# Limiting how many x-load DMAs the sync queue keeps in flight

A Trainium2 kernel in raw Bass, reviewed for correctness before it was run.

## The reference

~~~python
import numpy as np
import jax
import jax.numpy as jnp
def _softmax(x, axis=-1):
    return jax.nn.softmax(x, axis=axis)
def _gelu(x):
    return jax.nn.gelu(x, approximate=True)
def _silu(x):
    return jax.nn.silu(x)
def _sigmoid(x):
    return jax.nn.sigmoid(x)
def _layernorm(x, axis=-1, eps=1e-05):
    m = jnp.mean(x, axis=axis, keepdims=True)
    v = jnp.var(x, axis=axis, keepdims=True)
    return (x - m) / jnp.sqrt(v + eps)
def _scatter_add(tgt, idx, src, axis=0):
    return tgt.at[idx].add(src)
def _segment_sum(src, seg, n):
    return jax.ops.segment_sum(src, seg, n)
kernel_name = 'mk_conv_seq_d2_conv_nchw16_r2_356d16'
def setup_inputs(seed: int=0):
    np.random.seed(seed)
    _w = jnp.asarray
    def _rec_inputs():
        import jax
        import jax.numpy as jnp
        _gk = jax.random.key(seed)
        x = -7.109e-05 + 0.9999 * jax.random.normal(jax.random.fold_in(_gk, 1), (1, 16, 1024, 1024), jnp.float32)
        return x
    x = _rec_inputs()
    def _L0_conv_setup():
        import jax, jax.numpy as jnp
        import numpy as np
        EPS = 1e-06
        key = jax.random.key(seed)
        k0, k1, k2 = jax.random.split(key, 3)
        B, H, S, MW = (1, 16, 1024, 32)
        x = jax.random.normal(k0, (B, H, S, S), dtype=jnp.float32)
        W1 = jax.random.normal(k1, (1, MW), dtype=jnp.float32)
        b1 = jnp.zeros((MW,), dtype=jnp.float32)
        W2 = jax.random.normal(k2, (MW, H), dtype=jnp.float32) * (1.0 / np.sqrt(MW))
        b2 = jnp.zeros((H,), dtype=jnp.float32)
        c = jnp.float32(0.1)
        L_multiplier = jnp.float32(1.0)
        init_L = jnp.float32(512.0)
        return {'x': x, 'W1': W1, 'b1': b1, 'W2': W2, 'b2': b2, 'c': c, 'L_multiplier': L_multiplier, 'init_L': init_L}
    _L0_conv_all = _L0_conv_setup()
    _L0_conv_in = {k: v for k, v in _L0_conv_all.items() if k in ('W1', 'b1', 'W2', 'b2', 'c', 'L_multiplier', 'init_L')}
    del _L0_conv_all
    def _L1_conv_setup():
        import jax, jax.numpy as jnp
        import numpy as np
        B, N, T, S = (1, 16, 1024, 1024)
        G, I = (1, 2)
        M = N // G
        key = jax.random.key(seed)
        ks = jax.random.split(key, 8)
        return {'inputs': jax.random.normal(ks[0], (B, N, T, S), dtype=jnp.float32), 'qw1': jax.random.normal(ks[1], (B, T, G, I, M), dtype=jnp.float32) * 0.05, 'qw2': jax.random.normal(ks[2], (B, T, G, I, M), dtype=jnp.float32) * 0.05, 'kw1': jax.random.normal(ks[3], (B, S, G, I, M), dtype=jnp.float32) * 0.05, 'kw2': jax.random.normal(ks[4], (B, S, G, I, M), dtype=jnp.float32) * 0.05, 'qdd': jax.random.normal(ks[5], (B, T, G, M), dtype=jnp.float32) * 0.05, 'kdd': jax.random.normal(ks[6], (B, S, G, M), dtype=jnp.float32) * 0.05, 'w': jax.random.normal(ks[7], (G, M, M), dtype=jnp.float32) * 0.02}
    _L1_conv_all = _L1_conv_setup()
    _L1_conv_in = {k: v for k, v in _L1_conv_all.items() if k in ('qw1', 'qw2', 'kw1', 'kw2', 'qdd', 'kdd', 'w')}
    del _L1_conv_all
    return {'x': x, 'L0_conv_W1': _L0_conv_in['W1'], 'L0_conv_b1': _L0_conv_in['b1'], 'L0_conv_W2': _L0_conv_in['W2'], 'L0_conv_b2': _L0_conv_in['b2'], 'L0_conv_c': _L0_conv_in['c'], 'L0_conv_L_multiplier': _L0_conv_in['L_multiplier'], 'L0_conv_init_L': _L0_conv_in['init_L'], 'L1_conv_qw1': _L1_conv_in['qw1'], 'L1_conv_qw2': _L1_conv_in['qw2'], 'L1_conv_kw1': _L1_conv_in['kw1'], 'L1_conv_kw2': _L1_conv_in['kw2'], 'L1_conv_qdd': _L1_conv_in['qdd'], 'L1_conv_kdd': _L1_conv_in['kdd'], 'L1_conv_w': _L1_conv_in['w']}
def reference(x, L0_conv_W1, L0_conv_b1, L0_conv_W2, L0_conv_b2, L0_conv_c, L0_conv_L_multiplier, L0_conv_init_L, L1_conv_qw1, L1_conv_qw2, L1_conv_kw1, L1_conv_kw2, L1_conv_qdd, L1_conv_kdd, L1_conv_w):
    import jax
    import jax.numpy as jnp
    def _L0_conv_ref(x, W1, b1, W2, b2, c, L_multiplier, init_L):
        import jax, jax.numpy as jnp
        import numpy as np
        EPS = 1e-06
        S = x.shape[-1]
        idx = jnp.arange(S)
        rel = jnp.tril(idx[:, None] - idx[None, :]).astype(jnp.float32)
        threshold = jnp.abs(L_multiplier * init_L)
        pos = jnp.maximum(rel.max(axis=-1), threshold)[:, None]
        nd = jnp.log(jnp.abs(c * rel) + 1.0) / (jnp.log(jnp.abs(c * pos) + 1.0) + EPS)
        nd = nd.astype(x.dtype)
        h = jax.nn.relu(nd[..., None] * W1[0] + b1)
        bias = jnp.einsum('qkm,mh->qkh', h, W2) + b2
        return x + bias.transpose(2, 0, 1)[None]
    def _L1_conv_ref(inputs, qw1, qw2, kw1, kw2, qdd, kdd, w):
        import jax, jax.numpy as jnp
        import numpy as np
        B, N, T, S = (1, 16, 1024, 1024)
        G, I = (1, 2)
        M = N // G
        b, n, t, s = inputs.shape
        g, m = (w.shape[0], w.shape[1])
        x = inputs.reshape(b, g, m, t, s)
        wi = w + jnp.eye(m, dtype=w.dtype)
        ret = jnp.einsum('BGMTS,GMN->BGNTS', x, wi)
        hq = jnp.einsum('BGMTS,BTGIM->BGITS', x, qw1)
        ret = ret + jnp.einsum('BGITS,BTGIM->BGMTS', hq, qw2)
        hk = jnp.einsum('BGMTS,BSGIM->BGITS', x, kw1)
        ret = ret + jnp.einsum('BGITS,BSGIM->BGMTS', hk, kw2)
        ret = ret + jnp.einsum('BGMTS,BTGM->BGMTS', x, qdd)
        ret = ret + jnp.einsum('BGMTS,BSGM->BGMTS', x, kdd)
        return ret.reshape(b, n, t, s)
    def _gn(v, G=8, eps=1e-05):
        B_, C_, H_, W_ = v.shape
        g = v.reshape(B_, G, C_ // G, H_, W_)
        m = jnp.mean(g, axis=(2, 3, 4), keepdims=True)
        s = jnp.var(g, axis=(2, 3, 4), keepdims=True)
        return ((g - m) / jnp.sqrt(s + eps)).reshape(v.shape)
    def _ln_c(v, eps=1e-06):
        m = jnp.mean(v, axis=1, keepdims=True)
        s = jnp.var(v, axis=1, keepdims=True)
        return (v - m) / jnp.sqrt(s + eps)
    def _ln_t(v, eps=1e-05):
        m = jnp.mean(v, axis=-1, keepdims=True)
        s = jnp.var(v, axis=-1, keepdims=True)
        return (v - m) / jnp.sqrt(s + eps)
    def _to_tokens(v):
        B_, C_, H_, W_ = v.shape
        return v.reshape(B_, C_, H_ * W_).transpose(0, 2, 1)
    def _from_tokens(t, like):
        B_, C_, H_, W_ = like.shape
        return t.transpose(0, 2, 1).reshape(B_, C_, H_, W_)
    x = _L0_conv_ref(x, L0_conv_W1, L0_conv_b1, L0_conv_W2, L0_conv_b2, L0_conv_c, L0_conv_L_multiplier, L0_conv_init_L)
    x = _L1_conv_ref(x, L1_conv_qw1, L1_conv_qw2, L1_conv_kw1, L1_conv_kw2, L1_conv_qdd, L1_conv_kdd, L1_conv_w)
    return x
_drawn_inputs = setup_inputs
def setup_inputs(seed=0):
    import zlib
    import numpy as np
    out = dict(_drawn_inputs(seed))
    spreads = {'L0_conv_b1': (0.0, 0.1), 'L0_conv_b2': (0.0, 0.1)}
    factors = {'L1_conv_qw1': 4.033, 'L1_conv_qw2': 4.011, 'L1_conv_kw1': 3.98, 'L1_conv_kw2': 3.996}
    for name, (base, spread) in spreads.items():
        noise = np.random.default_rng([zlib.crc32(name.encode()), seed]).standard_normal(out[name].shape)
        drawn = base * np.exp(spread * noise) if base else spread * noise
        out[name] = jnp.asarray(drawn.astype(out[name].dtype))
    for name, factor in factors.items():
        out[name] = (out[name] * factor).astype(out[name].dtype)
    return out
~~~

## The kernel before

This version passed the check below.

~~~python
import concourse.bass as bass
from concourse import mybir
F32 = mybir.dt.float32
ALU = mybir.AluOpType
ACT = mybir.ActivationFunctionType
P = 128
H = 16
S = 1024
W = 128
BLOCKS = S // W
GS = 2
GROUPS = BLOCKS // GS
GP = H * GS
HID = 32
SLOTS = P // HID
ROWS = 8
COLS = ROWS * W
COL_TILES = W // ROWS
BANK = 512
REGION_TILES = (8,) + (15,) * 8
REGIONS = len(REGION_TILES)
FIRST_TILE = [sum(REGION_TILES[:k]) for k in range(REGIONS)]
ALL_TILES = S // ROWS
HALF_TILES = ALL_TILES // 2
HOME_TILES = max(REGION_TILES)
HOMES = 3
STORE_PIECES = {8: (2, 3, 3), 15: (2, 3, 3, 3, 4)}
LAST_STORES = (2, 3, 3, 3, 2, 1, 1)
LOAD_PIECES = {8: (1, 3, 4), 15: (1, 3, 3, 3, 4, 1)}
PORTIONS = (3, 3, 2)
SHARED_PORTIONS = (2, 2)
CHUNK = 32
CHUNK_TILES = CHUNK // ROWS
CHUNKS = S // CHUNK
A_RING = 2
UNIT = 16
UNIT_TILES = UNIT // ROWS
UNITS = S // UNIT
A_UNIT = H * GS * UNIT
RING = 3
SETUP_TILES = 4
TURN_AT = 4
PART = S // 2
TABLE = S + W - 1
DMA = 16
BLOCK_ORDER = (0, 4, 1, 5, 2, 6, 3, 7)
PER_PIECE = BLOCKS * DMA
EPS = 1e-6
SMALL_SCRATCH = 256
def build(nc, x, W1, b1, W2, b2, c, L_mult, init_L, qw1, qw2, kw1, kw2, qdd, kdd, w, out):
    a_mats = nc.dram_tensor("a_mats", (CHUNKS, H, H, CHUNK), F32, kind="Internal").ap()
    b_mats = nc.dram_tensor("b_mats", (BLOCKS, H, H, W), F32, kind="Internal").ap()
    late_scales = nc.dram_tensor("late_scales", (P, PART), F32, kind="Internal").ap()
    from contextlib import ExitStack
    with ExitStack() as ctx:
        def sb(name, shape):
            return ctx.enter_context(nc.sbuf_tensor(name, shape, F32))
        def sem(name):
            return ctx.enter_context(nc.semaphore(name))
        homes = sb("homes", [P, HOMES * HOME_TILES * COLS])
        mats_b = sb("mats_b", [P, GS * H * W])
        mats_in = sb("mats_in", [P, A_RING * H * CHUNK])
        mats_a = sb("mats_a", [P, 2 * A_UNIT])
        own_block = sb("own_block", [P, GS])
        hidden = sb("hidden", [P, RING, COLS])
        log_table = sb("log_table", [P, TABLE])
        row_scale = sb("row_scale", [P, PART])
        w2_blocks = sb("w2_blocks", [P, 2, P // 2])
        w1_col = sb("w1_col", [P, 1])
        b1_col = sb("b1_col", [P, 1])
        b2_col = sb("b2_col", [P, 2])
        relu_b1 = sb("relu_b1", [P, 1])
        zero_col = sb("zero_col", [P, 1])
        slot_col = sb("slot_col", [P, 1])
        c_col = sb("c_col", [P, 1])
        thr_col = sb("thr_col", [P, 3])
        spare_0 = homes[:, (REGION_TILES[0] + 1) * COLS:HOME_TILES * COLS]
        spare_2 = homes[:, (2 * HOME_TILES + REGION_TILES[0]) * COLS:HOMES * HOME_TILES * COLS]
        comp = {"a": spare_2[:, 0:2048], "b": spare_2[:, 2048:4096]}
        term = {"a": spare_0[:, 0:2048], "b": spare_2[:, 4096:6144]}
        turned = term
        first = {"a": spare_2[:, 6144:6400], "b": spare_2[:, 6400:6656]}
        second = {"a": spare_2[:, 6656:6912], "b": spare_2[:, 6912:7168]}
        diag = {"a": spare_0[:, 2048:2176], "b": spare_0[:, 2176:2304]}
        w_eye = spare_0[:, 2304:2560]
        ident = spare_0[:, 2560:2688]
        w2_rows = spare_0[:, 2688:2704]
        scale_late = spare_0[:, 2816:2816 + PART]
        main = ctx.enter_context(nc.psum_tensor("main", [P, 2, COLS], F32))
        bias = ctx.enter_context(nc.psum_tensor("bias", [P, 2, COLS], F32))
        weights_in = {"a": sem("weights_in_a"), "b": sem("weights_in_b")}
        consts_in = sem("consts_in")
        w2_in = sem("w2_in")
        w1_in = sem("w1_in")
        b2_in = sem("b2_in")
        zeroed = sem("zeroed")
        mats_zeroed = sem("mats_zeroed")
        own_made = sem("own_made")
        indices_made = sem("indices_made")
        ident_made = sem("ident_made")
        dve_step = sem("dve_step")
        w2_placed = sem("w2_placed")
        logs_wanted = sem("logs_wanted")
        logs_made = sem("logs_made")
        tables_made = sem("tables_made")
        comp_made = sem("comp_made")
        scales_out = sem("scales_out")
        scales_in = sem("scales_in")
        mats_out = {"a": sem("mats_out_a"), "b": sem("mats_out_b")}
        relu_b1_made = sem("relu_b1_made")
        table_loaded = sem("table_loaded")
        const_bias_made = sem("const_bias_made")
        const_bias_read = sem("const_bias_read")
        x_in = [sem(f"x_in{i}") for i in range(6)]
        a_in = [sem(f"a_in{i}") for i in range(A_RING)]
        unit_ready = sem("unit_ready")
        b_in = sem("b_in")
        nd_ready = sem("nd_ready")
        hidden_ready = sem("hidden_ready")
        hidden_used = sem("hidden_used")
        y_ready = sem("y_ready")
        y_const_ready = sem("y_const_ready")
        main_ready = sem("main_ready")
        main_taken = [sem(f"main_taken{i}") for i in range(2)]
        out_done = [sem(f"out_done{i}") for i in range(len(LAST_STORES))]
        def tile_of(k, T):
            return FIRST_TILE[k] + T
        def groups_of(u):
            return 1 if u < HALF_TILES else 2
        def hidden_index(u, g):
            return u + max(0, u - HALF_TILES) + g
        def hidden_tile(u, g):
            return hidden[:, hidden_index(u, g) % RING, :]
        def turned_tile(part, half):
            return half if part == "b" else 2 + TURN_AT + half
        def b_tile(k, C):
            if k == 0:
                return 2 + C + (2 if C >= TURN_AT else 0)
            return SETUP_TILES + FIRST_TILE[k] + COL_TILES * k + C
        def a_tile(k, T):
            return SETUP_TILES + FIRST_TILE[k] + COL_TILES * (k + 1) + T
        def a_tile_of(u):
            k = max(r for r in range(REGIONS) if FIRST_TILE[r] <= u)
            return a_tile(k, u - FIRST_TILE[k])
        def emptied(i):
            return main_taken[i % 2], i // 2 + 1
        def bias_step(k, T):
            return 1 + T * (COL_TILES + REGION_TILES[k] - 3) // (REGION_TILES[k + 1] - 1)
        def bias_tile_at(k, s):
            if k + 1 < REGIONS:
                for T in range(REGION_TILES[k + 1]):
                    if bias_step(k, T) == s:
                        return T
            return None
        def place_of_row(u):
            k = max(r for r in range(REGIONS) if FIRST_TILE[r] <= u)
            return k, COL_TILES + u - FIRST_TILE[k]
        def place_of_bias(u):
            k = max(r for r in range(REGIONS) if FIRST_TILE[r] <= u)
            return (k - 1, bias_step(k - 1, u - FIRST_TILE[k])) if k else (-1, u)
        def place_of_unit(w):
            return place_of_row((w - 1) * UNIT_TILES - 1) if w >= 2 else (0, COL_TILES - 4)
        def chunk_behind(u):
            if u == 0:
                return A_RING
            v, odd = divmod(u + 2 * CHUNK_TILES + 1, CHUNK_TILES)
            return v if odd == 0 and A_RING < v < CHUNKS else None
        def steps(k):
            return range(COL_TILES + REGION_TILES[k])
        def piece_start(sizes, i):
            return sum(sizes[:i])
        def times(pieces, i, k):
            return sum(i < len(pieces(r)) for r in range(k + 1))
        def store_pieces(k):
            return LAST_STORES if k == REGIONS - 1 else STORE_PIECES[REGION_TILES[k]]
        def load_pieces(k):
            return LOAD_PIECES[REGION_TILES[k]]
        def piece_of(sizes, T):
            return min(i for i in range(len(sizes)) if T < sum(sizes[:i + 1]))
        def x_landed(k, T):
            i = piece_of(load_pieces(k), T)
            return x_in[i], times(load_pieces, i, k) * PER_PIECE
        low_half, high_half, whole = slice(0, P // 2), slice(P // 2, P), slice(0, P)
        def y_slot(k, T):
            return k % HOMES * HOME_TILES + T
        def x_slot(k, T):
            return (y_slot(k, T) + 1) % (HOMES * HOME_TILES)
        def mixed_slot(k, T):
            return (k + 2) % HOMES * HOME_TILES + T
        def y_rows(into, k, T, b):
            at = homes[into, y_slot(k, T) * COLS:y_slot(k, T) * COLS + COLS]
            return at.rearrange("p (j s b) -> p b j s", s=W, b=2)[:, b]
        def x_rows(of, k, T, b):
            at = homes[of, x_slot(k, T) * COLS:x_slot(k, T) * COLS + COLS]
            return at.rearrange("p (j b s) -> p b j s", s=W, b=2)[:, b]
        def mixed_columns(k, C):
            at = homes[:, mixed_slot(k, 0) * COLS:mixed_slot(k, REGION_TILES[k]) * COLS]
            return at.rearrange("p (t s) -> p t s", s=W)[:, :, C * ROWS:(C + 1) * ROWS]
        def column_sums(k, C):
            half = main[:, b_tile(k, C) % 2, :].rearrange("p (s t) -> p t s", s=ROWS)
            return half[:, 0:REGION_TILES[k] * ROWS, :]
        def of_block(tensor, pitch, b, offset, dims):
            start = (b // GS) * GP + b % GS
            return bass.AP(tensor, start * pitch + offset, [[GS * pitch, H]] + dims)
        def home_rows(b, slot, n):
            return of_block(homes, HOMES * HOME_TILES * COLS, b, slot * COLS, [[W, n], [1, W]])
        def store_block(eng, k, i, b):
            T, n = piece_start(store_pieces(k), i), store_pieces(k)[i] * ROWS
            t0 = tile_of(k, T) * ROWS
            return eng.dma_start(out[0, :, t0:t0 + n, b * W:(b + 1) * W], home_rows(b, mixed_slot(k, T), n))
        def is_shared(k, i):
            return k == REGIONS - 1 or i == len(store_pieces(k)) - 1
        def portions_of(k, i):
            return SHARED_PORTIONS if is_shared(k, i) else PORTIONS
        def portion_blocks(k, i, p):
            sizes = portions_of(k, i)
            return BLOCK_ORDER[sum(sizes[:p]):sum(sizes[:p + 1])]
        def portions_at(k, s):
            found = []
            for r, step in ((k - 1, s + REGION_TILES[k - 1] if k else -1), (k, s - COL_TILES)):
                if r < 0:
                    continue
                for i in range(len(store_pieces(r))):
                    p = step - piece_start(store_pieces(r), i + 1)
                    if 0 <= p < len(portions_of(r, i)):
                        found.append((r, i, p))
            return found
        def rank_one(eng, part, i, dst):
            shape = [P, BLOCKS, H, H]
            u = first[part].rearrange("p (b i m) -> p b i m", b=BLOCKS, i=2)[:, :, i, :]
            v = second[part].rearrange("p (b i m) -> p b i m", b=BLOCKS, i=2)[:, :, i, :]
            return eng.tensor_tensor(dst.rearrange("p (b m n) -> p b m n", b=BLOCKS, m=H),
                                     u.unsqueeze(3).to_broadcast(shape), v.unsqueeze(2).to_broadcast(shape), ALU.mult)
        def diagonal(ap, blocks):
            return bass.AP(ap.tensor, ap.offset, [list(ap.ap[0]), [H * H, blocks], [H + 1, H]])
        block = ctx.enter_context(nc.Block())
        @block.sync
        def _(sp):
            def load_compact(part, v1, v2, vd):
                for dst, src in ((first[part], v1), (second[part], v2)):
                    sp.dma_start(dst.rearrange("p (b i) -> p b i", b=BLOCKS),
                                 src.rearrange("o (b p) g i m -> p (o b) (g i m)", p=P)).then_inc(weights_in[part], DMA)
                sp.dma_start(diag[part].rearrange("p (b m) -> p b m", b=BLOCKS),
                             vd.rearrange("o (b p) g m -> p (o b) (g m)", p=P)).then_inc(weights_in[part], DMA)
            def load_x(k, i):
                T, n = piece_start(load_pieces(k), i), load_pieces(k)[i]
                if k >= 1 and T + 1 >= HOME_TILES:
                    sp.wait_ge(out_done[0], times(store_pieces, 0, k - 1) * PER_PIECE)
                elif k >= 2 and T + 1 < REGION_TILES[k - 2]:
                    left = piece_of(store_pieces(k - 2), min(T + n, REGION_TILES[k - 2] - 1))
                    sp.wait_ge(out_done[left], times(store_pieces, left, k - 2) * PER_PIECE)
                t0 = tile_of(k, T) * ROWS
                for b in BLOCK_ORDER:
                    sp.dma_start(home_rows(b, x_slot(k, T), n * ROWS),
                                 x[0, :, t0:t0 + n * ROWS, b * W:(b + 1) * W]).then_inc(x_in[i], DMA)
            def load_mats_a(v):
                if v >= A_RING:
                    sp.wait_ge(unit_ready, (v - A_RING + 1) * (CHUNK // UNIT))
                for g in range(GROUPS):
                    src = bass.AP(a_mats.tensor, v * H * H * CHUNK, [[H * CHUNK, H], [0, GS], [1, H * CHUNK]])
                    sp.dma_start(mats_in[GP * g:GP * (g + 1), v % A_RING * H * CHUNK:(v % A_RING + 1) * H * CHUNK], src)\
                        .then_inc(a_in[v % A_RING], DMA)
            def store_upper(k, i):
                taken, count = emptied(a_tile(k, piece_start(store_pieces(k), i + 1) - 1))
                sp.wait_ge(taken, count)
                for b in BLOCK_ORDER[sum(SHARED_PORTIONS):]:
                    store_block(sp, k, i, b).then_inc(out_done[i], DMA)
            def load_mats_b():
                for b in range(BLOCKS):
                    sp.dma_start(of_block(mats_b, GS * H * W, b, b % GS * W, [[GS * W, H], [1, W]]),
                                 b_mats[b]).then_inc(b_in, DMA)
            def save_mats(part):
                for half in range(2):
                    taken, count = emptied(turned_tile(part, half))
                    sp.wait_ge(taken, count)
                    src = turned[part][:, half * COLS:(half + 1) * COLS]
                    m = slice(half * (H // 2), (half + 1) * (H // 2))
                    if part == "b":
                        dst = b_mats[:, m].rearrange("b m n j -> (m n) b j")
                        src = src.rearrange("p (b j) -> p b j", b=BLOCKS)
                    else:
                        dst = a_mats[:, m].rearrange("v m n e -> (m n) v e")
                        src = src.rearrange("p (v e) -> p v e", e=CHUNK)
                    sp.dma_start(dst, src).then_inc(mats_out[part], DMA)
            load_compact("b", kw1, kw2, kdd)
            load_x(0, 0)
            load_compact("a", qw1, qw2, qdd)
            sp.dma_start(w_eye, w.rearrange("g m n -> g (m n)").partition_broadcast(P)).then_inc(weights_in["a"], DMA)
            load_x(0, 1)
            load_x(0, 2)
            save_mats("b")
            sp.wait_ge(mats_out["b"], 2 * DMA)
            sp.wait_ge(mats_zeroed, 1)
            load_mats_b()
            for i in range(3):
                load_x(1, i)
            save_mats("a")
            load_x(1, 3)
            sp.wait_ge(mats_out["a"], 2 * DMA)
            for v in range(A_RING):
                load_mats_a(v)
            load_x(1, 4)
            sp.wait_ge(tables_made, 3)
            sp.dma_start(late_scales, scale_late).then_inc(scales_out, DMA)
            loaded = [3, 5] + [0] * (REGIONS - 2)
            for k in range(REGIONS):
                while k + 1 < REGIONS and loaded[k + 1] < 5:
                    load_x(k + 1, loaded[k + 1])
                    loaded[k + 1] += 1
                if k == 2:
                    sp.wait_ge(scales_out, DMA)
                    sp.wait_ge(nd_ready, PART // 2 // ROWS)
                    sp.dma_start(row_scale[:, 0:PART // 2], late_scales[:, 0:PART // 2]).then_inc(scales_in, DMA)
                if k == 4:
                    sp.wait_ge(nd_ready, PART // ROWS)
                    sp.dma_start(row_scale[:, PART // 2:], late_scales[:, PART // 2:]).then_inc(scales_in, DMA)
                for T in range(REGION_TILES[k]):
                    v = chunk_behind(tile_of(k, T))
                    if v is not None:
                        load_mats_a(v)
                    if k + 1 < REGIONS and T == min(6, REGION_TILES[k] - 4):
                        load_x(k + 1, 5)
                    if k + 1 < REGIONS and T == REGION_TILES[k] - 2:
                        store_upper(k, len(store_pieces(k)) - 1)
                    if k == REGIONS - 1:
                        for i in range(len(store_pieces(k))):
                            if T == piece_start(store_pieces(k), i + 1) - 1:
                                store_upper(k, i)
                    if k + 2 < REGIONS and T in (7, 10, 13):
                        load_x(k + 2, loaded[k + 2])
                        loaded[k + 2] += 1
            for i in range(len(out_done)):
                sp.wait_ge(out_done[i], times(store_pieces, i, REGIONS - 1) * PER_PIECE)
        @block.gpsimd
        def _(pool):
            nc.gpsimd.iota(log_table[:], pattern=[[1, TABLE]], base=-(W - 1), channel_multiplier=0,
                           allow_small_or_imprecise_dtypes=True).then_inc(indices_made, 1)
            pool.wait_ge(indices_made, 1)
            for q in range(SLOTS):
                nc.gpsimd.iota(slot_col[HID * q:HID * (q + 1), :], pattern=[[1, 1]], base=W * q,
                               channel_multiplier=0, allow_small_or_imprecise_dtypes=True).then_inc(indices_made, 1)
            pool.wait_ge(indices_made, SLOTS + 1)
            nc.gpsimd.memset(ident, 0.0).then_inc(ident_made, 1)
            pool.wait_ge(ident_made, 1)
            nc.gpsimd.affine_select(out=ident, in_=ident, compare_op=ALU.not_equal, fill=1.0, base=0,
                                    pattern=[[-1, P]], channel_multiplier=1).then_inc(ident_made, 1)
            pool.wait_ge(ident_made, 2)
            pool.wait_ge(tables_made, 1)
            pool.wait_ge(logs_made, 2)
            pool.wait_ge(own_made, 1)
            tile_of_hidden = [u for u in range(ALL_TILES) for g in range(groups_of(u))]
            spread = 0
            def spread_unit(w):
                v, half = divmod(w, CHUNK // UNIT)
                pool.wait_ge(a_in[v % A_RING], (v // A_RING + 1) * GROUPS * DMA)
                if w >= 2:
                    pool.wait_ge(main_ready, a_tile_of((w - 1) * UNIT_TILES - 1) + 1)
                rows = mats_in[:, v % A_RING * H * CHUNK:(v % A_RING + 1) * H * CHUNK]\
                    .rearrange("p (n e) -> p n e", n=H)[:, :, half * UNIT:(half + 1) * UNIT]
                nc.gpsimd.tensor_tensor(
                    mats_a[:, w % 2 * A_UNIT:(w % 2 + 1) * A_UNIT].rearrange("p (n b e) -> p n b e", n=H, b=GS),
                    rows.unsqueeze(2).to_broadcast([P, H, GS, UNIT]),
                    bass.AP(own_block, 0, [[GS, P], [0, H], [1, GS], [0, UNIT]]), ALU.mult).then_inc(unit_ready, 1)
            for u in range(ALL_TILES):
                t0 = u * ROWS
                if t0 == W:
                    pool.wait_ge(tables_made, 2)
                if t0 == PART:
                    pool.wait_ge(scales_in, DMA)
                if t0 == PART + PART // 2:
                    pool.wait_ge(scales_in, 2 * DMA)
                for g in range(groups_of(u)):
                    h = hidden_index(u, g)
                    while h >= RING and spread < UNITS and place_of_unit(spread) <= place_of_bias(tile_of_hidden[h - RING]):
                        spread_unit(spread)
                        spread += 1
                    if h >= RING:
                        pool.wait_ge(hidden_used, h - RING + 1)
                    logs = log_table[:, t0 - SLOTS * W * g:t0 - SLOTS * W * g + ROWS]
                    scales = row_scale[:, t0 % PART:t0 % PART + ROWS]
                    nc.gpsimd.tensor_tensor(
                        hidden_tile(u, g).rearrange("p (j s) -> p j s", j=ROWS),
                        bass.AP(logs.tensor, logs.offset, [list(logs.ap[0]), [1, ROWS], [1, W]]),
                        bass.AP(scales.tensor, scales.offset, [list(scales.ap[0]), [1, ROWS], [0, W]]),
                        ALU.mult).then_inc(nd_ready, 1)
            while spread < UNITS:
                spread_unit(spread)
                spread += 1
        @block.scalar
        def _(act):
            act.dma_start(c_col[:], c.partition_broadcast(P)).then_inc(consts_in, DMA)
            act.dma_start(thr_col[:, 0:1], L_mult.partition_broadcast(P)).then_inc(consts_in, DMA)
            act.dma_start(thr_col[:, 1:2], init_L.partition_broadcast(P)).then_inc(consts_in, DMA)
            for col, vector in ((w1_col, W1), (b1_col, b1)):
                act.dma_start(col[:, 0:1], bass.AP(vector.tensor, vector.offset, [[0, SLOTS], [1, HID], [1, 1]]))\
                    .then_inc(w1_in, DMA)
            act.dma_start(w2_rows[:], bass.AP(W2.tensor, W2.offset, [[0, SLOTS], [H, HID], [1, H]])).then_inc(w2_in, DMA)
            for g in range(GROUPS):
                act.dma_start(b2_col[GP * g:GP * (g + 1), 0:1],
                              bass.AP(b2.tensor, b2.offset, [[1, H], [0, GS], [1, 1]])).then_inc(b2_in, DMA)
            act.wait_ge(zeroed, 1)
            nc.scalar.activation(relu_b1[:], zero_col[:], ACT.Ln, bias=1.0).then_inc(table_loaded, 1)
            act.wait_ge(logs_wanted, 1)
            nc.scalar.activation(row_scale[:, 0:W], row_scale[:, 0:W], ACT.Ln, bias=1.0, scale=c_col[:, 0:1])\
                .then_inc(logs_made, 1)
            act.wait_ge(logs_wanted, 2)
            nc.scalar.activation(log_table[:], log_table[:], ACT.Ln, bias=1.0, scale=c_col[:, 0:1]).then_inc(logs_made, 1)
            for part in (row_scale[:, W:], scale_late):
                nc.scalar.activation(part, part, ACT.Ln, bias=1.0, scale=c_col[:, 0:1]).then_inc(logs_made, 1)
            act.wait_ge(w1_in, 2 * DMA)
            act.wait_ge(table_loaded, 1)
            nc.scalar.activation(relu_b1[:], b1_col[:], ACT.Relu).then_inc(relu_b1_made, 1)
            nc.scalar.activation(mats_b[:], zero_col[:].to_broadcast([P, GS * H * W]), ACT.Copy)\
                .then_inc(mats_zeroed, 1)
            def make_hidden(u):
                for g in range(groups_of(u)):
                    act.wait_ge(nd_ready, hidden_index(u, g) + 1)
                    nc.scalar.activation(hidden_tile(u, g), hidden_tile(u, g), ACT.Relu, bias=b1_col[:, 0:1])\
                        .then_inc(hidden_ready, 1)
            def add_const_bias(k, T):
                if groups_of(tile_of(k, T)) == 2:
                    return
                landed, count = x_landed(k, T)
                act.wait_ge(landed, count)
                if tile_of(k, T):
                    act.wait_ge(y_const_ready, tile_of(k, T))
                for b in range(2):
                    add = nc.scalar.activation(y_rows(high_half, k, T, b), x_rows(high_half, k, T, b),
                                               ACT.Identity, bias=b2_col[high_half, 1:2])
                add.then_inc(y_const_ready, 1)
            def take_turned(part):
                for half in range(2):
                    i = turned_tile(part, half)
                    act.wait_ge(main_ready, i + 1)
                    nc.scalar.activation(turned[part][:, half * COLS:(half + 1) * COLS], main[:, i % 2, :], ACT.Copy)\
                        .then_inc(main_taken[i % 2], 1)
            def take_b(k, C):
                if k == 1 and C == 0:
                    act.wait_ge(mats_out["a"], 2 * DMA)
                    act.wait_ge(scales_out, DMA)
                act.wait_ge(main_ready, b_tile(k, C) + 1)
                nc.scalar.activation(mixed_columns(k, C), column_sums(k, C), ACT.Copy)\
                    .then_inc(main_taken[b_tile(k, C) % 2], 1)
            for T in range(REGION_TILES[0]):
                make_hidden(tile_of(0, T))
                if T == 0:
                    act.wait_ge(const_bias_read, 1)
                add_const_bias(0, T)
                if T == 2:
                    take_turned("b")
            for k in range(REGIONS):
                if k + 1 < REGIONS:
                    make_hidden(tile_of(k + 1, 0))
                for s in steps(k):
                    for r, i, p in portions_at(k, s):
                        if p == 0:
                            taken, count = emptied(a_tile(r, piece_start(store_pieces(r), i + 1) - 1))
                            act.wait_ge(taken, count)
                        for b in portion_blocks(r, i, p):
                            store_block(act, r, i, b).then_inc(out_done[i], DMA)
                    if s == TURN_AT and k == 0:
                        take_turned("a")
                    if s < COL_TILES and (k == 0 or s % 2 == 0):
                        take_b(k, s)
                    T = bias_tile_at(k, s)
                    if T is not None:
                        if T + 1 < REGION_TILES[k + 1]:
                            make_hidden(tile_of(k + 1, T + 1))
                        add_const_bias(k + 1, T)
            r = REGIONS - 1
            for i in range(len(store_pieces(r))):
                for p in range(len(portions_of(r, i))):
                    if piece_start(store_pieces(REGIONS - 1), i + 1) + p >= REGION_TILES[REGIONS - 1]:
                        if p == 0:
                            taken, count = emptied(a_tile(REGIONS - 1, piece_start(store_pieces(REGIONS - 1), i + 1) - 1))
                            act.wait_ge(taken, count)
                        for b in portion_blocks(r, i, p):
                            store_block(act, REGIONS - 1, i, b).then_inc(out_done[i], DMA)
        @block.vector
        def _(dve):
            counted = [0]
            def step(instruction):
                counted[0] += 1
                instruction.then_inc(dve_step, 1)
                dve.wait_ge(dve_step, counted[0])
            def absolute(ap):
                return dve.scalar_tensor_tensor(out=ap, in0=ap, scalar=-1.0, in1=ap, op0=ALU.mult, op1=ALU.max)
            dve.memset(zero_col[:], 0.0).then_inc(zeroed, 1)
            dve.memset(w2_blocks[:], 0.0).then_inc(zeroed, 1)
            dve.wait_ge(consts_in, 3 * DMA)
            step(absolute(c_col[:]))
            step(dve.tensor_tensor(thr_col[:, 2:3], thr_col[:, 0:1], thr_col[:, 1:2], ALU.mult))
            step(absolute(thr_col[:, 2:3]))
            dve.wait_ge(indices_made, SLOTS + 1)
            dve.tensor_scalar(row_scale[:, 0:W], log_table[:, W - 1:2 * W - 1], thr_col[:, 2:3], None, ALU.max)\
               .then_inc(logs_wanted, 1)
            step(dve.tensor_scalar(row_scale[:, W:], log_table[:, 2 * W - 1:W - 1 + PART], thr_col[:, 2:3], None, ALU.max))
            step(dve.tensor_scalar(scale_late, log_table[:, W - 1 + PART:], thr_col[:, 2:3], None, ALU.max))
            dve.tensor_scalar(log_table[:], log_table[:], slot_col[:, 0:1], 0.0, ALU.subtract, ALU.max)\
               .then_inc(logs_wanted, 1)
            def compact(part):
                dve.wait_ge(weights_in[part], DMA * (3 + (part == "a")))
                if part == "a":
                    eye = diagonal(w_eye, 1)
                    step(dve.tensor_scalar(eye, eye, 1.0, None, ALU.add))
                rank_one(dve, part, 0, comp[part])
                step(rank_one(dve, part, 1, term[part]))
                step(dve.tensor_tensor(comp[part], comp[part], term[part], ALU.add))
                if part == "a":
                    blocks = comp[part].rearrange("p (b f) -> p b f", b=BLOCKS)
                    step(dve.tensor_tensor(blocks, blocks, w_eye.unsqueeze(1).to_broadcast([P, BLOCKS, H * H]), ALU.add))
                on = diagonal(comp[part], BLOCKS)
                dve.tensor_tensor(on, on, diag[part].rearrange("p (b m) -> p b m", b=BLOCKS), ALU.add)\
                   .then_inc(comp_made, 1)
            def invert(scales):
                step(dve.tensor_scalar(scales, scales, EPS, None, ALU.add))
                step(dve.reciprocal(scales, scales))
                dve.tensor_scalar(scales, scales, w1_col[:, 0:1], None, ALU.mult).then_inc(tables_made, 1)
            dve.wait_ge(logs_made, 1)
            dve.wait_ge(w1_in, 2 * DMA)
            invert(row_scale[:, 0:W])
            dve.wait_ge(ident_made, 2)
            dve.tensor_reduce(own_block[:], ident.rearrange("p (q b) -> p b q", b=GS), mybir.AxisListType.X, ALU.add)\
               .then_inc(own_made, 1)
            dve.wait_ge(w2_in, DMA)
            dve.wait_ge(zeroed, 2)
            for q in range(SLOTS):
                at = q // GS * GP + q % GS
                rows_q = w2_rows[HID * q:HID * (q + 1), :]
                dve.tensor_copy(bass.AP(w2_blocks, HID * q * P + at, [[P, HID], [P // 2, 2], [GS, H]]),
                                rows_q.unsqueeze(1).to_broadcast([HID, 2, H])).then_inc(w2_placed, 1)
            compact("b")
            dve.wait_ge(b2_in, GROUPS * DMA)
            step(dve.tensor_copy(b2_col[:, 1:2], b2_col[:, 0:1]))
            dve.wait_ge(const_bias_made, 1)
            dve.tensor_tensor(b2_col[P // 2:, 1:2], b2_col[P // 2:, 0:1], bias[P // 2:, 1, 0:1], ALU.add)\
               .then_inc(const_bias_read, 1)
            dve.wait_ge(const_bias_read, 1)
            def take_b(k, C):
                if k == 1 and C == 1:
                    dve.wait_ge(mats_out["a"], 2 * DMA)
                    dve.wait_ge(scales_out, DMA)
                dve.wait_ge(main_ready, b_tile(k, C) + 1)
                dve.tensor_copy(mixed_columns(k, C), column_sums(k, C)).then_inc(main_taken[b_tile(k, C) % 2], 1)
            def finish_tile(k, T):
                if T == 0:
                    for C in range(COL_TILES - 2, COL_TILES):
                        taken, count = emptied(b_tile(k, C))
                        dve.wait_ge(taken, count)
                i = a_tile(k, T)
                dve.wait_ge(main_ready, i + 1)
                at = homes[:, mixed_slot(k, T) * COLS:mixed_slot(k, T + 1) * COLS]
                dve.tensor_tensor(at, main[:, i % 2, :], at, ALU.add).then_inc(main_taken[i % 2], 1)
            def falling(u, b, first_partition, partitions):
                return bass.AP(bias, first_partition * 2 * COLS + u % 2 * COLS + b * BANK + W - 1,
                               [[2 * COLS, partitions], [W, ROWS // 2], [-1, W]])
            def add_bias(k, T):
                u = tile_of(k, T)
                landed, count = x_landed(k, T)
                dve.wait_ge(landed, count)
                if u:
                    dve.wait_ge(y_ready, u)
                if u == HALF_TILES:
                    dve.wait_ge(y_const_ready, HALF_TILES)
                dve.wait_ge(hidden_used, hidden_index(u, groups_of(u) - 1) + 1)
                both = groups_of(u) == 2
                rows = whole if both else low_half
                for b in range(2):
                    add = dve.scalar_tensor_tensor(
                        out=y_rows(rows, k, T, b), in0=falling(u, b, 0 if both else b * (P // 2), P if both else P // 2),
                        scalar=b2_col[rows, 0:1], in1=x_rows(rows, k, T, b), op0=ALU.add, op1=ALU.add)
                add.then_inc(y_ready, 1)
            for T in range(REGION_TILES[0]):
                add_bias(0, T)
            compact("a")
            dve.wait_ge(logs_made, 4)
            for k in range(REGIONS):
                for s in steps(k):
                    if s >= COL_TILES:
                        finish_tile(k, s - COL_TILES)
                    elif k and not (s % 2 == 0):
                        take_b(k, s)
                    T = bias_tile_at(k, s)
                    if T is not None:
                        add_bias(k + 1, T)
                    if k == 0 and T == 1:
                        invert(row_scale[:, W:])
                    if k == 0 and T == 3:
                        invert(scale_late)
        @block.tensor
        def _(pe):
            def transposes(part):
                pe.wait_ge(comp_made, 1 + (part == "a"))
                for half in range(2):
                    i = turned_tile(part, half)
                    if i >= 2:
                        taken, count = emptied(i - 2)
                        pe.wait_ge(taken, count)
                    for b in range(BLOCKS):
                        at = (2 * b + half) * P
                        mm = pe.transpose(main[:, i % 2, b * P:(b + 1) * P], comp[part][:, at:at + P], ident)
                    mm.then_inc(main_ready, 1)
            pe.wait_ge(ident_made, 2)
            pe.wait_ge(w2_placed, SLOTS)
            pe.wait_ge(relu_b1_made, 1)
            pe.matmul(bias[high_half, 1, 0:1], w2_blocks[:, 1, :], relu_b1[:, 0:1], start=True, stop=True)\
              .then_inc(const_bias_made, 1)
            pe.wait_ge(const_bias_read, 1)
            def of_group(g):
                return slice(GP * g, GP * (g + 1))
            def staggered(j, g):
                return (j + (ROWS // 2) * (g % 2)) % ROWS
            def a_weights(g, w, row):
                pitch = 2 * A_UNIT
                return bass.AP(mats_a, GP * g * pitch + w % 2 * A_UNIT + row, [[pitch, GP], [UNIT, GP]])
            def b_weights(g, col):
                return bass.AP(mats_b, GP * g * GP * W + col, [[GP * W, GP], [W, GP]])
            def y_row(k, T, g, j):
                at = y_slot(k, T) * COLS + j // 2 * 2 * W
                return homes[of_group(g), at:at + 2 * W].rearrange("p (s b) -> p s b", b=2)[:, :, j % 2]
            def y_column(k, g, col):
                rows = homes[of_group(g), y_slot(k, 0) * COLS:y_slot(k, REGION_TILES[k]) * COLS]
                return rows.rearrange("p (j s b) -> p j s b", s=W, b=2)[:, :, col, :]
            def a_rows(k, T):
                i = a_tile(k, T)
                w, part = divmod(tile_of(k, T), UNIT_TILES)
                pe.wait_ge(unit_ready, w + 1)
                taken, count = emptied(i - 2)
                pe.wait_ge(taken, count)
                for n in range(ROWS):
                    for g in range(GROUPS):
                        j = staggered(n, g)
                        mm = pe.matmul(main[of_group(g), i % 2, j * W:(j + 1) * W], a_weights(g, w, part * ROWS + j),
                                       y_row(k, T, g, j), start=True, stop=True)
                mm.then_inc(main_ready, 1)
            def b_columns(k, C):
                i = b_tile(k, C)
                taken, count = emptied(i - 2)
                pe.wait_ge(taken, count)
                for n in range(ROWS):
                    for g in range(GROUPS):
                        j = staggered(n, g)
                        mm = pe.matmul(main[of_group(g), i % 2, j * W:j * W + REGION_TILES[k] * ROWS],
                                       b_weights(g, C * ROWS + j), y_column(k, g, C * ROWS + j), start=True, stop=True)
                mm.then_inc(main_ready, 1)
            def bias_tile(u):
                if u >= 2:
                    pe.wait_ge(y_ready, u - 1)
                groups = groups_of(u)
                pe.wait_ge(hidden_ready, hidden_index(u, groups - 1) + 1)
                for b in range(2):
                    for g in range(groups):
                        into = low_half if (g if groups == 2 else b) == 0 else high_half
                        rows = hidden_tile(u, g).rearrange("p (j b s) -> p b j s", s=W, b=2)[:, b]
                        mm = pe.matmul(bias[into, u % 2, b * BANK:(b + 1) * BANK], w2_blocks[:, g, :], rows,
                                       start=True, stop=True)
                        if b == 1:
                            mm.then_inc(hidden_used, 1)
            for T in range(REGION_TILES[0]):
                if T == 2:
                    transposes("b")
                bias_tile(tile_of(0, T))
            for k in range(REGIONS):
                pe.wait_ge(y_ready, tile_of(k, REGION_TILES[k]))
                if FIRST_TILE[k] < HALF_TILES:
                    pe.wait_ge(y_const_ready, min(HALF_TILES, tile_of(k, REGION_TILES[k])))
                if k == 0:
                    pe.wait_ge(b_in, PER_PIECE)
                for s in steps(k):
                    if k == 0 and s == TURN_AT:
                        transposes("a")
                    if s < COL_TILES:
                        b_columns(k, s)
                    else:
                        a_rows(k, s - COL_TILES)
                    T = bias_tile_at(k, s)
                    if T is not None:
                        bias_tile(tile_of(k + 1, T))
_INS = ["x", "L0_conv_W1", "L0_conv_b1", "L0_conv_W2", "L0_conv_b2", "L0_conv_c", "L0_conv_L_multiplier",
        "L0_conv_init_L", "L1_conv_qw1", "L1_conv_qw2", "L1_conv_kw1", "L1_conv_kw2", "L1_conv_qdd", "L1_conv_kdd",
        "L1_conv_w"]
def kernel(**inputs):
    import numpy as np
    import concourse.bacc as bacc
    from concourse.bass_utils import run_bass_kernel_spmd
    nc = bacc.Bacc("TRN2", target_bir_lowering=False, num_devices=1, dynamic_dma_scratch_size=SMALL_SCRATCH)
    arrays, args = {}, []
    for name in _INS:
        a = np.ascontiguousarray(inputs[name])
        if a.ndim < 2 and a.size == 1:
            a = a.reshape(1, 1)
        arrays[f"in_{name}"] = a
        args.append(nc.dram_tensor(f"in_{name}", a.shape, mybir.dt.from_np(a.dtype), kind="ExternalInput").ap())
    result = nc.dram_tensor("out_mixed", (1, H, S, S), F32, kind="ExternalOutput").ap()
    build(nc, *args, result)
    r = run_bass_kernel_spmd(nc, [arrays], core_ids=[0])
    return r.results[0]["out_mixed"]
~~~

## The change

The sync engine loads each piece of x as eight block DMAs. The change keeps a list of the DMAs begun and, from region 2 on, holds each new load until the one four places earlier has landed. That limits prefetch to a window of four, so stores and matrix loads should find the shared DMA engines less crowded. Data placement and the consumers' waits stay as they were.

~~~diff
--- before.py
+++ after.py
@@ -26,8 +26,9 @@
 HOMES = 3
 STORE_PIECES = {8: (2, 3, 3), 15: (2, 3, 3, 3, 4)}
 LAST_STORES = (2, 3, 3, 3, 2, 1, 1)
 LOAD_PIECES = {8: (1, 3, 4), 15: (1, 3, 3, 3, 4, 1)}
+WINDOW = 4
 PORTIONS = (3, 3, 2)
 SHARED_PORTIONS = (2, 2)
 CHUNK = 32
 CHUNK_TILES = CHUNK // ROWS
@@ -241,17 +242,22 @@
                     sp.dma_start(dst.rearrange("p (b i) -> p b i", b=BLOCKS),
                                  src.rearrange("o (b p) g i m -> p (o b) (g i m)", p=P)).then_inc(weights_in[part], DMA)
                 sp.dma_start(diag[part].rearrange("p (b m) -> p b m", b=BLOCKS),
                              vd.rearrange("o (b p) g m -> p (o b) (g m)", p=P)).then_inc(weights_in[part], DMA)
+            begun = []
             def load_x(k, i):
                 T, n = piece_start(load_pieces(k), i), load_pieces(k)[i]
                 if k >= 1 and T + 1 >= HOME_TILES:
                     sp.wait_ge(out_done[0], times(store_pieces, 0, k - 1) * PER_PIECE)
                 elif k >= 2 and T + 1 < REGION_TILES[k - 2]:
                     left = piece_of(store_pieces(k - 2), min(T + n, REGION_TILES[k - 2] - 1))
                     sp.wait_ge(out_done[left], times(store_pieces, left, k - 2) * PER_PIECE)
                 t0 = tile_of(k, T) * ROWS
-                for b in BLOCK_ORDER:
+                for nth, b in enumerate(BLOCK_ORDER):
+                    begun.append((x_in[i], (times(load_pieces, i, k) - 1) * PER_PIECE + (nth + 1) * DMA))
+                    if k >= 2:
+                        landed, count = begun[-1 - WINDOW]
+                        sp.wait_ge(landed, count)
                     sp.dma_start(home_rows(b, x_slot(k, T), n * ROWS),
                                  x[0, :, t0:t0 + n * ROWS, b * W:(b + 1) * W]).then_inc(x_in[i], DMA)
             def load_mats_a(v):
                 if v >= A_RING:
~~~

## The check

The check is the build for the chip, then a run in the instruction-level simulator with its race detector on. The run must end, and the outputs must be finite and agree with the reference within bounds. The ways it can end:

A. it passes
B. a data race: two accesses to the same memory (SBUF, PSUM or DRAM) that nothing orders, a PSUM bank conflict among them
C. a semaphore race: a wait that different increments can meet, or an increment or clear that is not ordered with a wait and can change what the wait sees
D. deadlock or hang: instructions wait on each other for ever, whether the build finds the cycle, the simulator stops, or the run times out
E. NaN or inf turns up in an output or on the way
F. wrong values: finite, but they differ from the reference by more than the check allows
G. a read of memory that was never written or still holds another tile's data, or an access out of bounds
H. the build refuses the kernel: no space, an operand or instruction that the hardware rules do not allow, or a check of the builder such as low-precision accumulation
I. the chip stops the program with an error

## The review, before the run

The only changed code is `load_x`. Each DMA records the value that `x_in[i]` should hold once it has landed. For `k >= 2` the sync engine waits on `begun[-1 - WINDOW]` before it issues.

**List indexing.** The current entry is appended first, so `begun[-5]` is the DMA four places back. Regions 0 and 1 append without waiting, so the list is long enough by region 2. Safe.

**Counts.** `(times(load_pieces, i, k) - 1) * PER_PIECE + (nth + 1) * DMA` is the running total for piece index `i`. Region 0 lacks pieces 3 to 5, and `times` allows for that. Each index is loaded in rising `k`, so every target is reachable.

**Deadlock.** Each new wait names a load already issued on the same engine. Such a load needs no further action from any engine, so no cycle can form. The delay reaches `load_mats_a` and `store_upper`, but nothing that an issued load depends on waits for those.

**Data.** Addresses, sizes and slots are unchanged. The wait on `out_done[left]` still guards the overwritten homes. Consumers still wait through `x_landed` for a multiple of 128, the sum of all eight DMAs. No read relies on the new waits, so a wait that passes early harms no value. PSUM, SBUF layout and numerics are untouched.

**What each new wait can mean.** Take the first windowed piece, `load_x(2, 0)`, issued at region 0, T = 7, after `load_x(1, 5)`.
- For nth = 0 to 3 the targets are `x_in[5]` at 80, 96, 112 and 128.
- These are already settled. `store_upper(0, 2)` at T = 6 waits for `a_tile(0, 7)` to be emptied.
- The vector engine empties that tile at step 23. `add_bias(1, 14)`, at step 22, has by then waited for `x_in[5] >= 128`.
- For nth = 4 the target is `x_in[0] >= 2 * 128 + 16 = 272`.
- Before this piece the semaphore stands at 256. Four DMAs, for blocks 0, 4, 1 and 5, have just been issued, each adding 16 to that same semaphore, and nothing orders their completions.

The wait is meant for block 0, but block 4, 1 or 5 can meet it. So can a mixture: with sixteen heads as the outer dimension each DMA uses sixteen engines, and each engine posts its own +1. The Trainium skill's page "DMA: Bandwidth & Descriptors" says completion is not FIFO per issuing engine. It also says two in-flight DMAs sharing a semaphore can satisfy an intermediate threshold before the earlier one has landed. Its remedy is one semaphore per in-flight slot.

The same pattern returns for nth = 4 to 7 of every later piece. The first four waits of a following piece name partial counts of the previous piece's semaphore, generally while its last four DMAs are in flight.

**Contrast with the earlier waits.** They take a DMA semaphore only at a total that all issued increments must reach: `consts_in` at `3 * DMA`, `mats_out` at `2 * DMA`, `b_in` and `x_in` at multiples of `PER_PIECE`. Where a later batch reuses a semaphore, another dependency separates it, as `unit_ready` does for `a_in`. That the old version passed therefore says nothing in favour of partial counts.

The least trusted place is `sp.wait_ge(landed, count)` inside the block loop, first at nth = 4 of `load_x(2, 0)`. A detector that treats DMAs of one queue as unordered must report a wait that different increments can meet. The version passes only if the checker assumes in-order completion on the queue, or ignores waits that guard no data.

Chances: A 20%, B 2%, C 73%, D 2%, E 0.5%, F 1%, G 0.5%, H 0.5%, I 0.5%.

Forecast: C.

## The result

The version failed with a semaphore race.

~~~text
SemaphoreRace: SP (I-191) waits for semaphore $125 x_in0 >= 272, which can be met by SP (I-183) (incremented it to 272) and also by SP (I-189) (incremented it to 320): on hardware the wait may pass after either.
~~~

## The repair

A later version passed the same check. Against the failing version:

~~~diff
--- before.py
+++ after.py
@@ -27,7 +27,9 @@
 STORE_PIECES = {8: (2, 3, 3), 15: (2, 3, 3, 3, 4)}
 LAST_STORES = (2, 3, 3, 3, 2, 1, 1)
 LOAD_PIECES = {8: (1, 3, 4), 15: (1, 3, 3, 3, 4, 1)}
-WINDOW = 4
+PAIRS = 4
+OPEN_PAIRS = 4
+MIXING_PAIRS = 2
 PORTIONS = (3, 3, 2)
 SHARED_PORTIONS = (2, 2)
 CHUNK = 32
@@ -112,7 +114,7 @@
         table_loaded = sem("table_loaded")
         const_bias_made = sem("const_bias_made")
         const_bias_read = sem("const_bias_read")
-        x_in = [sem(f"x_in{i}") for i in range(6)]
+        x_in = [sem(f"x_in{q}") for q in range(PAIRS)]
         a_in = [sem(f"a_in{i}") for i in range(A_RING)]
         unit_ready = sem("unit_ready")
         b_in = sem("b_in")
@@ -178,9 +180,14 @@
             return LOAD_PIECES[REGION_TILES[k]]
         def piece_of(sizes, T):
             return min(i for i in range(len(sizes)) if T < sum(sizes[:i + 1]))
-        def x_landed(k, T):
+        LOAD_ORDER = [(0, 0), (0, 1), (0, 2)] + [(1, i) for i in range(6)]
+        for k in range(2, REGIONS):
+            LOAD_ORDER += [(k, i) for i in range(6)]
+        def wait_for_x(eng, k, T):
             i = piece_of(load_pieces(k), T)
-            return x_in[i], times(load_pieces, i, k) * PER_PIECE
+            if T == piece_start(load_pieces(k), i):
+                for landed in x_in:
+                    eng.wait_ge(landed, (LOAD_ORDER.index((k, i)) + 1) * GS * DMA)
         low_half, high_half, whole = slice(0, P // 2), slice(P // 2, P), slice(0, P)
         def y_slot(k, T):
             return k % HOMES * HOME_TILES + T
@@ -243,7 +250,6 @@
                                  src.rearrange("o (b p) g i m -> p (o b) (g i m)", p=P)).then_inc(weights_in[part], DMA)
                 sp.dma_start(diag[part].rearrange("p (b m) -> p b m", b=BLOCKS),
                              vd.rearrange("o (b p) g m -> p (o b) (g m)", p=P)).then_inc(weights_in[part], DMA)
-            begun = []
             def load_x(k, i):
                 T, n = piece_start(load_pieces(k), i), load_pieces(k)[i]
                 if k >= 1 and T + 1 >= HOME_TILES:
@@ -252,13 +258,13 @@
                     left = piece_of(store_pieces(k - 2), min(T + n, REGION_TILES[k - 2] - 1))
                     sp.wait_ge(out_done[left], times(store_pieces, left, k - 2) * PER_PIECE)
                 t0 = tile_of(k, T) * ROWS
-                for nth, b in enumerate(BLOCK_ORDER):
-                    begun.append((x_in[i], (times(load_pieces, i, k) - 1) * PER_PIECE + (nth + 1) * DMA))
-                    if k >= 2:
-                        landed, count = begun[-1 - WINDOW]
-                        sp.wait_ge(landed, count)
-                    sp.dma_start(home_rows(b, x_slot(k, T), n * ROWS),
-                                 x[0, :, t0:t0 + n * ROWS, b * W:(b + 1) * W]).then_inc(x_in[i], DMA)
+                for q in range(PAIRS):
+                    earlier = LOAD_ORDER.index((k, i)) * PAIRS + q - (OPEN_PAIRS if k < 2 else MIXING_PAIRS)
+                    if earlier >= 0:
+                        sp.wait_ge(x_in[earlier % PAIRS], (earlier // PAIRS + 1) * GS * DMA)
+                    for b in BLOCK_ORDER[q * GS:(q + 1) * GS]:
+                        sp.dma_start(home_rows(b, x_slot(k, T), n * ROWS),
+                                     x[0, :, t0:t0 + n * ROWS, b * W:(b + 1) * W]).then_inc(x_in[q], DMA)
             def load_mats_a(v):
                 if v >= A_RING:
                     sp.wait_ge(unit_ready, (v - A_RING + 1) * (CHUNK // UNIT))
@@ -426,8 +432,7 @@
             def add_const_bias(k, T):
                 if groups_of(tile_of(k, T)) == 2:
                     return
-                landed, count = x_landed(k, T)
-                act.wait_ge(landed, count)
+                wait_for_x(act, k, T)
                 if tile_of(k, T):
                     act.wait_ge(y_const_ready, tile_of(k, T))
                 for b in range(2):
@@ -562,8 +567,7 @@
                                [[2 * COLS, partitions], [W, ROWS // 2], [-1, W]])
             def add_bias(k, T):
                 u = tile_of(k, T)
-                landed, count = x_landed(k, T)
-                dve.wait_ge(landed, count)
+                wait_for_x(dve, k, T)
                 if u:
                     dve.wait_ge(y_ready, u)
                 if u == HALF_TILES:
~~~

## Which parts matter

Each of these was run through the same check:

- the repair without its part at lines 115 to 115 (from `x_in = [sem(f"x_in{i}") for i in range(6)]`) of the failing version: deadlocked ("DeadlockException: Deadlock detected! / simulate(): machine quiescent with 52 timeline(s) still parked — deadlock: /   core 0 I-1000: parked on DeviceAcquire { device: Engine { engine: Pool, component: WAIT_STAGE }, role: OTHER, parts: DeviceParts { mask: 65535, mode: 0 } }")
- the repair without its part at lines 246 to 246 (from `begun = []`) of the failing version: passed the check

## Why

**The lines.** `begun.append((x_in[i], (times(load_pieces, i, k) - 1) * PER_PIECE + (nth + 1) * DMA))` records a running count for each of the eight block DMAs of a piece, partial for all but the last. `landed, count = begun[-1 - WINDOW]` and `sp.wait_ge(landed, count)` then wait for such a count. All eight DMAs of a piece increment the one semaphore `x_in[i]`, and nothing orders their completions.

**The message by arithmetic.** The value 272 is 2 * 128 + 16, so the entry is `times` = 3, `nth` = 0: the first block DMA of `load_x(2, 0)`. An entry that is read is read four appends later, so this wait stands at `nth` = 4 of the same piece.

By then `x_in[0]` holds 256 from `load_x(0, 0)` and `load_x(1, 0)`. The DMAs for blocks 0, 4, 1 and 5 have been issued on top, bringing the running total to 272, 288, 304 and 320. I-183 is the one counted to 272 and I-189 the one counted to 320. Two instruction numbers per trip put I-191 at the fifth trip.

If I-189 finishes first, its 16 lifts the semaphore from 256 to 272 and the wait passes while block 0 is still in flight. The count cannot say which DMA has landed.

The earlier waits of that piece, on `x_in[5]` at 80 to 128, were not the ones reported. That fits the chain through `store_upper(0, 2)`, by which `x_in[5]` has already reached 128.

**What cures it.** The new `load_x` loop issues two DMAs per pair, both on `x_in[q]`, and waits on `x_in` only at multiples of `GS * DMA`, the sum of a whole pair.

- For `k < 2`, a pair waits for the pair four back, which uses the same semaphore.
- For `k >= 2`, it waits for the pair two back. From the third pair of region 2 on, the pair four back was already awaited when the pair two back was issued. For the first two pairs it belongs to `load_x(1, 5)`, which the chain through `store_upper(0, 2)` shows to have landed.

So one pair at most is in flight per semaphore, and each threshold is everything issued on it so far. Only that pair can meet it. This is a cure, not a silencing.

**What goes with it.** Pieces now share the four semaphores, so consumers must wait on all of them. `wait_for_x` does so at `(LOAD_ORDER.index((k, i)) + 1) * GS * DMA`. It waits only at a piece's first tile; later tiles follow on the same engine.

The waits for `k < 2` keep a later piece from meeting a consumer's count. Neither `wait_for_x` nor those waits was removed alone (not run).

**The runs of parts.** Without the line that sizes `x_in` to `PAIRS`, six semaphores remain, while `x_in[q]` is incremented only for q = 0 to 3. `for landed in x_in:` then waits for 32 on `x_in[4]`, which nothing raises.

In code order the scalar engine stops there in `add_const_bias(0, 0)`, ahead of `make_hidden` for tile 1, and the vector engine stops in `add_bias(0, 0)`. The tensor engine lacks `hidden_ready` for tile 1, and Pool, out of ring slots, lacks `hidden_used`. That fits the parked Pool timeline printed, though the message does not say which wait I-1000 is. This deadlock shows that the size must match the loops; it does not test the race.

Removing the deletion of `begun = []` still passed: an unused list has nothing to do with the fault.

**Not settled.** The tool's message names one race; whether it would also report the like waits in later pieces is not shown. Why it names I-189 rather than the DMAs between is not shown.

## On a chip

The wait could pass early on a chip, since the Trainium skill's page "DMA: Bandwidth & Descriptors" says that completion is not FIFO per issuing engine and that DMAs in flight on one semaphore can fill each other's count. By the code the harm is only a looser window: no buffer depends on the throttle, and consumers still wait for multiples of `PER_PIECE`. No chip run is shown.

## The review in hindsight

The forecast was right, down to the wait: it named nth = 4 of `load_x(2, 0)`, "`x_in[0] >= 2 * 128 + 16 = 272`", which is the tool's message. The deciding step was to put real numbers on the semaphore at that trip, 256 settled and four unordered increments of 16 outstanding. The next was to see that every earlier DMA wait took a total instead, so the old version's pass proved nothing about partial counts. It also kept the harmless data path apart from the ambiguous wait and closed the `x_in[5]` waits with a chain of code.

One small slip: "The first four waits of a following piece name partial counts". The fourth names the full total of the previous piece, as its own 128 for `x_in[5]` shows; only three are partial. The forecast did not depend on it.

## What to carry to other kernels

When a throttle or window is added to DMAs that share a semaphore, write down at each wait the settled value and every increment, from any engine, that may be in flight before the wait passes. If nothing orders the completions of those DMAs, and the threshold is above the settled value and less than the sum of all issued increments, different DMAs can meet it, even if the wait guards no data. Give each in-flight batch its own semaphore, wait for the whole batch, and let no second batch start on it before that. When semaphores are regrouped, check that every one a consumer loops over is also incremented.
